# A change to a kernel

A Trainium2 kernel in raw Bass. Each change is traced through the code before it is run; then its result is given, and at the end why.

## The inputs

From the reference program:

~~~python
kernel_name = 'mk_xattn_ffn_d1_seqx_r4_a8d2b6'
~~~

The reference program's inputs, by name, type and shape:

~~~text
x: float32 [16, 256, 256]
ctx_1024: float32 [16, 77, 256]
L0_xattn_w_q: float32 [256, 256]
L0_xattn_b_q: float32 [256]
L0_xattn_w_k: float32 [256, 256]
L0_xattn_b_k: float32 [256]
L0_xattn_w_v: float32 [256, 256]
L0_xattn_b_v: float32 [256]
L0_xattn_w_o: float32 [256, 256]
L0_xattn_b_o: float32 [256]
L0_ffn_router_w: float32 [256, 8]
L0_ffn_gate_w: float32 [8, 256, 1024]
L0_ffn_up_w: float32 [8, 256, 1024]
L0_ffn_down_w: float32 [8, 1024, 256]
~~~

## The kernel

This version passes the check below. Parts that the changes do not touch are left out, as marked.

~~~python
from contextlib import ExitStack
import numpy as np
import concourse.bass as bass
from concourse import mybir
from concourse.alu_op_type import AluOpType as ALU
F32 = mybir.dt.float32
F16 = mybir.dt.float16
I32 = mybir.dt.int32
U32 = mybir.dt.uint32
ACT = mybir.ActivationFunctionType
AX = mybir.AxisListType
P = 128
B, S, D = 16, 256, 256
KS = 77
H, DK = 16, 16
E, F = 8, 1024
T = B * S
KC = D // P
NT = S // P
FC = F // P
HG = 4
UNITS = NT * H // HG
VW = DK + 1
# ... lines 24 to 28 left out
PAD = 2 * TS
REGION = T + PAD
RW = D + E + 1
WCOLS = 3 * KC * F
PIECE = 512
PIECES = WCOLS // PIECE
# ... lines 35 to 41 stand in the diff
LOW = -3.0e38
class At:
    def __init__(self, plus, reg=None, times=0):
        self.plus, self.reg, self.times = plus, reg, times
    def __add__(self, n):
        return At(self.plus + n, self.reg, self.times)
    def __sub__(self, n):
        return self + (-n)
    def value(self, per, k=0):
        n = per * self.plus + k
        return n if self.reg is None else self.reg * (per * self.times) + n
def after(eng, sem, value):
    if not isinstance(value, int) or value > 0:
        eng.wait_ge(sem, value)
def apart(eng, passed):
    eng.sem_inc(passed, 1)
def build(nc, x, ctx_t, w_q, b_q, w_k, b_k, w_v, b_v, w_o, b_o, router_w, gate_w, up_w, down_w, out):
# ... lines 59 to 61 left out
    with ExitStack() as stack:
# ... lines 63 to 66 left out
        def sem(name):
            return stack.enter_context(nc.semaphore(name))
        ident = sb("ident", [P, P])
        ident16 = sb("ident16", [P, P], F16)
        before = sb("before", [P, P], F16)
        ones16 = sb("ones16", [P, P], F16)
        minus16 = sb("minus16", [P, P], F16)
        head_mask = sb("head_mask", [P, P // DK], F16)
# ... lines 75 to 79 left out
        w_stage = sb("w_stage", [P, 4, KC, D])
        w_hi = sb("w_hi", [P, 4, KC, D], F16)
        w_lo = sb("w_lo", [P, 4, KC, D], F16)
        r_stage = sb("r_stage", [P, KC, E])
        r_hi = sb("r_hi", [P, KC, E], F16)
        r_lo = sb("r_lo", [P, KC, E], F16)
# ... lines 86 to 88 left out
        bk32 = sb("bk32", [P, KC])
        bv = sb("bv", [KS, D])
        bv32 = sb("bv32", [KS, D])
        bo = sb("bo", [P, D])
        xin = sb("xin", [P, NT, D])
        xn = sb("xn", [P, NT, D])
# ... lines 95 to 100 left out
        xt_hi = sb("xt_hi", [P, KC, S], F16)
        xt_lo = sb("xt_lo", [P, KC, S], F16)
        q_hi = sb("q_hi", [P, 2, KC, S], F16)
        q_lo = sb("q_lo", [P, 2, KC, S], F16)
        cx = sb("cx", [P, KC, KS])
        cx_hi = sb("cx_hi", [P, KC, KS], F16)
        cx_lo = sb("cx_lo", [P, KC, KS], F16)
        k_full = sb("k_full", [P, KC, KS])
        v_full = sb("v_full", [KS, D])
        k_parts = sb("k_parts", [P, 2, KC, KS], F16)
        k_diag = sb("k_diag", [P, 2, 2, KC, P // DK, KS], F16)
        v_parts = sb("v_parts", [KS, 2, 2, H, VW], F16)
        row_max = sb("row_max", [P, 2, HG])
        probs = sb("probs", [P, 2, HG, KS])
        pt_hi = sb("pt_hi", [KS, 2, HG * P], F16)
        pt_lo = sb("pt_lo", [KS, 2, HG * P], F16)
        inv_sum = sb("inv_sum", [P, H])
        att = sb("att", [P, NT, D])
        at_hi = sb("at_hi", [P, KC, S], F16)
        at_lo = sb("at_lo", [P, KC, S], F16)
        xres = sb("xres", [P, NT, D])
        x2 = sb("x2", [P, NT, D])
        x2n = sb("x2n", [P, NT, D])
        x2t = sb("x2t", [P, KC, 2, S], F16)
# ... lines 125 to 129 left out
        both16 = sb("both16", [P, NT, E], F16)
# ... lines 131 to 150 left out
        e_hi = sb("e_hi", [P, 2, WCOLS], F16)
        e_lo = sb("e_lo", [P, 2, WCOLS], F16)
        raw = sb("raw", [P, 2, RW])
        tail_in = sb("tail_in", [P, 2, E + 1])
        xg = sb("xg", [P, KC, 2, TS], F16)
        g_act = sb("g_act", [P, 2, 512])
        h_full = sb("h_full", [P, 2, 512])
        h_hi = sb("h_hi", [P, FC, TS], F16)
        h_lo = sb("h_lo", [P, FC, TS], F16)
        w_row = sb("w_row", [P, 2])
        tok_row = sb("tok_row", [P, 2], U32)
        y_sb = sb("y_sb", [P, 2, D])
# ... lines 163 to 173 stand in the diff
        ps_xt = [banks[6 + c][:, 0:TS].bitcast(F16).rearrange("p (l s) -> p l s", l=2) for c in range(KC)]
        passed = sem("passed")
        w_in = sem("w_in")
        r_in = sem("r_in")
        e_in = sem("e_in")
# ... lines 179 to 183 left out
        x_in = sem("x_in")
        xres_in = sem("xres_in")
        cx_in = sem("cx_in")
        xn_ready = sem("xn_ready")
        xt_turned = sem("xt_turned")
        xt_hi_ready = sem("xt_hi_ready")
        xt_lo_ready = sem("xt_lo_ready")
        q_made = sem("q_made")
        q_hi_ready = sem("q_hi_ready")
        q_lo_ready = sem("q_lo_ready")
        cx_hi_ready = sem("cx_hi_ready")
# ... lines 195 to 202 stand in the diff
        exp_ready = sem("exp_ready")
        p_turned = sem("p_turned")
        pt_hi_ready = sem("pt_hi_ready")
        p_rest = sem("p_rest")
# ... lines 207 to 217 left out
        x_summed = sem("x_summed")
        x2_summed = sem("x2_summed")
        ln = sem("ln")
        x2n_ready = sem("x2n_ready")
# ... lines 222 to 234 left out
        slots_ready = sem("slots_ready")
        row_hi_ready = sem("row_hi_ready")
        row_ready = sem("row_ready")
# ... lines 238 to 266 left out
        def batches(eng, body):
            for first in range(STAGES):
                body(*[At(first - stage) if first >= stage else None for stage in range(STAGES)])
            with eng.Fori(0, (B - STAGES) // 2) as k:
                for odd in range(2):
                    body(*[At(STAGES + odd - stage, k, 2) for stage in range(STAGES)])
            for first in range(B, B + STAGES - 1):
                body(*[At(first - stage) if first - stage < B else None for stage in range(STAGES)])
        def unit(c, b, a, u):
            at, v = (c, u + UNITS) if u < 0 else (b, u) if u < UNITS else (a, u - UNITS)
            return (at, v) if at else None
        def low_done(eng, i, u):
            back, v = divmod(u, UNITS)
            on_act = v in LOW_ON_ACT
            done = [w for w in range(v + 1) if (w in LOW_ON_ACT) == on_act]
            per = len(LOW_ON_ACT) if on_act else UNITS - len(LOW_ON_ACT)
            after(eng, lo_by_act if on_act else lo_by_dve, i.value(per, per * back + len(done)))
        def of_act(u):
            return len([w for w in LOW_ON_ACT if w <= u])
# ... lines 286 to 293 left out
        def _(sp):
            for n, w in enumerate((w_q, w_k, w_v, w_o)):
                sp.dma_start(w_stage[:, n, :, :], w.rearrange("(c p) e -> p c e", p=P)).then_inc(w_in, 16)
            sp.dma_start(xin[:], x_tiles[0]).then_inc(x_in, 16)
# ... lines 298 to 300 left out
            sp.dma_start(bv[:], b_v.partition_broadcast(KS)).then_inc(r_in, 16)
# ... lines 302 to 305 left out
            def load_a(j):
                after(sp, xn_ready, j.value(NT))
                sp.dma_start(xin[:], x_tiles[bass.ds(j.value(1), 1)].rearrange("a p t d -> p (a t) d")).then_inc(x_in, 16)
                after(sp, cx_lo_ready, j.value(1))
                sp.dma_start(cx[:], ctx_t[bass.ds(j.value(1), 1)].rearrange("a (c p) k -> p (a c) k", p=P)).then_inc(cx_in, 16)
            def store_c(j):
                after(sp, x2_ready, j.value(1, 1))
                sp.dma_start(out_tiles[bass.ds(j.value(1), 1)].rearrange("a p t d -> p (a t) d"), x2[:]).then_inc(x2_out, 16)
# ... lines 314 to 318 left out
            with sp.Fori(0, B - 3) as k:
# ... lines 320 to 322 left out
            for j in range(B - 3, B):
                store_c(At(j))
                if j + 1 < B:
                    load_c(At(j + 1))
            def pad_expert(e):
                at = sp.value_load(pad_i[0:1, bass.ds(e, 1)], min_val=0, max_val=E * REGION - PAD)
                for half in range(PAD // TS):
                    sp.dma_start(rows_dram[bass.ds(at + half * TS, TS), :].rearrange("(s p) w -> p s w", p=P),
                                 pads[:]).then_inc(pad_out, 16)
            sp.wait_ge(tables_ready, 5)
            sp.wait_ge(scattered, SCATTER * B)
# ... lines 334 to 350 left out
            sp.wait_ge(x2_out, 16 * B)
# ... lines 352 to 354 left out
        def _(pe):
            def three(dst, a_hi, a_lo, b_hi, b_lo, chunks):
                for c in range(chunks):
                    pe.matmul(dst, a_hi(c), b_hi(c), start=c == 0, stop=False)
                    pe.matmul(dst, a_hi(c), b_lo(c), start=False, stop=False)
                    mm = pe.matmul(dst, a_lo(c), b_hi(c), start=False, stop=c == chunks - 1)
# ... lines 361 to 380 stand in the diff
                for m in range(KC):
                    mm = three(ps_a[:, m * S:(m + 1) * S],
                               lambda c: w_hi[:, 0, c, m * P:(m + 1) * P], lambda c: w_lo[:, 0, c, m * P:(m + 1) * P],
                               lambda c: xt_hi[:, c, :], lambda c: xt_lo[:, c, :], KC)
                mm.then_inc(q_made, 1)
            def score(i, par, u):
                t, v = divmod(u, UNITS // NT)
# ... lines 388 to 394 stand in the diff
                      lambda c: q_hi[:, par, m, t * P:(t + 1) * P], lambda c: q_lo[:, par, m, t * P:(t + 1) * P],
                      lambda c: keys[0], lambda c: keys[1], 1).then_inc(s_made, 1)
            def turn_probs(i, u):
                after(pe, exp_ready, i.value(UNITS, u + 1))
                low_done(pe, i, u - 2)
                for h in range(HG):
                    mm = pe.matmul(ps_probs[u % 2][0:KS, h * P:(h + 1) * P], probs[:, u % 2, h, :], ident[:], is_transpose=True,
                                   start=h == 0, stop=h == HG - 1)
                mm.then_inc(p_turned, 1)
            def take_high(i, u):
                after(pe, pt_hi_ready, i.value(UNITS, u + 1))
                pe.matmul(ps_probs[u % 2][0:KS, :], minus16[0:KS, 0:KS], pt_hi[:, u % 2, :],
                          start=False, stop=True, skip_group_check=True).then_inc(p_rest, 1)
# ... lines 408 to 414 stand in the diff
                for g in range(HG):
                    h = v * HG + g
                    mm = three(ps_att[:, h * VW:(h + 1) * VW],
                               lambda c: pt_hi[:, u % 2, g * P:(g + 1) * P], lambda c: pt_lo[:, u % 2, g * P:(g + 1) * P],
                               lambda c: v_parts[:, par, 0, h, :], lambda c: v_parts[:, par, 1, h, :], 1)
                mm.then_inc(pv_made, 1)
            def turn_att(j):
                after(pe, att_ready, j.value(NT, NT))
                after(pe, x2_ready, j.value(1))
                for t in range(NT):
                    for c in range(KC):
                        mm = pe.transpose(ps_c[:, c * S + t * P:c * S + (t + 1) * P], att[:, t, c * P:(c + 1) * P], ident[:])
                mm.then_inc(at_turned, 1)
            def project_o(j):
                after(pe, at_lo_ready, j.value(1, 1))
                for t in range(NT):
                    mm = three(ps_c[:, t * D:(t + 1) * D],
# ... lines 432 to 440 stand in the diff
                        for t in range(NT):
                            mm = pe.transpose(ps_x2t[:, c, l, t * P:(t + 1) * P],
                                              parts[:, t, l * D + c * P:l * D + (c + 1) * P], ident16[:])
                mm.then_inc(x2_turned, 1)
            def router(r):
                after(pe, x2t_ready, r.value(1, 1))
                for t in range(NT):
                    mm = three(ps_logits[:, t, :],
# ... lines 449 to 451 left out
            def ranks(r):
                after(pe, both_ready, r.value(1, 1))
                pe.matmul(ps_ranks[0], before[:], both16[:, 0, :], start=True, stop=True)
                pe.matmul(ps_ranks[1], before[:], both16[:, 1, :], start=True, stop=False)
                pe.matmul(ps_ranks[1], ones16[:], both16[:, 0, :], start=False, stop=True)
                pe.matmul(ps_ranks[2], ones16[:], both16[:, 0, :], start=True, stop=False)
                pe.matmul(ps_ranks[2], ones16[:], both16[:, 1, :], start=False, stop=True).then_inc(ranks_made, 1)
# ... lines 459 to 476 stand in the diff
                        if at:
                            stage(at)
            batches(pe, body)
            def turn_rows(g):
                pe.wait_ge(raw_in, g * 16 + 16)
                parts = raw[:, :, 0:D].bitcast(F16)
                for c in range(KC):
                    for s in range(2):
                        for l in range(2):
                            mm = pe.transpose(ps_xt[c][:, l, s * P:(s + 1) * P],
                                              parts[:, s, l * D + c * P:l * D + (c + 1) * P], ident16[:])
                mm.then_inc(xg_turned, 1)
            def gate_up(g, parity, s):
# ... lines 490 to 494 left out
                for k in range(2):
                    f = 2 * s + k
                    for m, dst in ((0, ps_gate[s % 2]), (1, ps_up[s % 2])):
                        at = lambda c: m * KC * F + c * F + f * P
                        mm = three(dst[:, k * TS:(k + 1) * TS],
                                   lambda c: e_hi[:, parity, at(c):at(c) + P], lambda c: e_lo[:, parity, at(c):at(c) + P],
                                   lambda c: xg[:, c, 0, :], lambda c: xg[:, c, 1, :], KC)
                mm.then_inc(gu_made, 1)
            def down(g, parity, s):
# ... lines 504 to 506 left out
                for k in range(2):
                    f = 2 * s + k
                    at = 2 * KC * F + f * D
                    for half in range(2):
                        lhs = [h[:, f, half * P:(half + 1) * P] for h in (h_hi, h_lo)]
                        rhs = [w[:, parity, at:at + D] for w in (e_hi, e_lo)]
                        pe.matmul(ps_y[half][:, 0:D], lhs[0], rhs[0], start=f == 0, stop=False)
                        pe.matmul(ps_y[half][:, 0:D], lhs[0], rhs[1], start=False, stop=False)
                        mm = pe.matmul(ps_y[half][:, 0:D], lhs[1], rhs[0], start=False, stop=f == FC - 1)
# ... lines 516 to 539 left out
        def _(act):
# ... lines 541 to 546 left out
            def split_x(j):
                after(act, xt_turned, j.value(1, 1))
                after(act, q_made, j.value(1))
                act.activation(xt_hi[:].rearrange("p c s -> p (c s)"), ps_a[:], ACT.Copy).then_inc(xt_hi_ready, 1)
            def split_q(j, par):
                after(act, q_made, j.value(1, 1))
                after(act, s_made, j.value(UNITS, -UNITS))
                for m in range(KC):
                    act.activation(q_hi[:, par, m, :], ps_a[:, m * S:(m + 1) * S], ACT.Identity,
                                   bias=bq32[:, m:m + 1]).then_inc(q_hi_ready, 1)
# ... lines 557 to 559 left out
            def split_probs(i, u):
                after(act, p_turned, i.value(UNITS, u + 1))
                after(act, pv_made, i.value(UNITS, u - 1))
                act.activation(pt_hi[:, u % 2, :], ps_probs[u % 2][0:KS, :], ACT.Copy).then_inc(pt_hi_ready, 1)
            def split_att(j):
                after(act, at_turned, j.value(1, 1))
                after(act, o_made, j.value(1))
                act.activation(at_hi[:].rearrange("p c s -> p (c s)"), ps_c[:], ACT.Copy).then_inc(at_hi_ready, 1)
            def copy_x2(r):
                after(act, x2_turned, r.value(1, 1))
                act.activation(x2t[:].rearrange("p c l s -> p (c l s)"), ps_x2t[:].rearrange("p c l s -> p (c l s)"),
                               ACT.Copy).then_inc(x2t_ready, 1)
            def router_exp(r):
                after(act, shift_ready, r.value(1, 1))
                act.activation(expl[:], expl[:], ACT.Exp, scale=1.0 / WS).then_inc(expl_ready, 1)
            def low_probs(i, u):
                after(act, p_rest, i.value(len(LOW_ON_ACT), of_act(u)))
                act.activation(pt_lo[:, u % 2, :], ps_probs[u % 2][0:KS, :], ACT.Copy).then_inc(lo_by_act, 1)
            def norm(j, which, src, dst, used, per, ready, m):
                after(act, ln, m.value(LN_STEPS, LN_STEPS))
                after(act, used, j.value(per))
                for t in range(NT):
                    at = which * NT + t
                    act.activation(dst[:, t, :], src[:, t, :], ACT.Identity, bias=ln_bias[:, at:at + 1],
# ... lines 584 to 602 stand in the diff
            batches(act, body)
            def split_weights(e, parity, n):
                cols = slice(n * PIECE, (n + 1) * PIECE)
                act.activation(e_hi[:, parity, cols], e_stage[:, cols], ACT.Copy, scale=WS).then_inc(e_hi_ready, 1)
            act.wait_ge(e_in, 48)
# ... lines 608 to 640 left out
        def _(dve):
            def twos(ap):
                return ap.unsqueeze(2)
            for n in range(4):
                dve.wait_ge(w_hi_ready, n + 1)
                dve.scalar_tensor_tensor(w_lo[:, n, :, :].rearrange("p c e -> p (c e)"),
                                         w_stage[:, n, :, :].rearrange("p c e -> p (c e)"), WS,
                                         w_hi[:, n, :, :].rearrange("p c e -> p (c e)"), ALU.mult, ALU.subtract).then_inc(w_lo_ready, 1)
            dve.wait_ge(w_hi_ready, 5)
            dve.scalar_tensor_tensor(r_lo[:], r_stage[:], WS, r_hi[:], ALU.mult, ALU.subtract).then_inc(w_lo_ready, 1)
            dve.wait_ge(r_in, 80)
            for full, scaled in ((bq, bq32), (bk, bk32), (bv, bv32)):
                dve.tensor_scalar(scaled[:], full[:], WS, None, ALU.mult).then_inc(bias_ready, 1)
# ... lines 654 to 658 left out
            def sum_x(j, which, src, come, per, ready):
                after(dve, come, j.value(per, per))
                for t in range(NT):
                    ins = dve.bn_stats(ln_stats[:, which * NT + t, :], src[:, t, :])
                ins.then_inc(ready, 1)
            def statistics(m, n, c):
# ... lines 665 to 667 left out
                def step(ins):
                    nonlocal done
                    ins.then_inc(ln, 1)
# ... lines 671 to 673 left out
                if n:
                    after(dve, x_summed, n.value(1, 1))
# ... lines 676 to 678 left out
                for at in range(2 * NT)[cols]:
                    ins = dve.bn_aggr(ln_mv[:, at, :], ln_stats[:, at, :])
                step(ins)
                yield
                settle()
                step(dve.tensor_scalar(var, mv[:, :, 1], EPS, None, ALU.add))
# ... lines 685 to 689 left out
                if n:
                    after(dve, xn_ready, n.value(NT))
                if c:
                    after(dve, x2n_ready, c.value(NT))
                step(dve.tensor_scalar(rstd.bitcast(I32), tmp.bitcast(I32), -1.0, float(RSQRT_SEED), ALU.mult, ALU.add))
                for _ in range(3):
                    yield
                    settle()
                    step(dve.tensor_tensor(tmp, rstd, rstd, ALU.mult))
                    yield
                    settle()
                    step(dve.scalar_tensor_tensor(tmp, tmp, -0.5, var, ALU.mult, ALU.mult))
                    yield
                    settle()
                    step(dve.scalar_tensor_tensor(rstd, tmp, 1.5, rstd, ALU.add, ALU.mult))
                yield
                settle()
                step(dve.scalar_tensor_tensor(bias, mv[:, :, 0], -1.0, rstd, ALU.mult, ALU.mult))
                assert done == LN_STEPS
            def low_x(j):
                after(dve, xt_hi_ready, j.value(1, 1))
                dve.tensor_tensor(xt_lo[:].rearrange("p c s -> p (c s)"), ps_a[:], xt_hi[:].rearrange("p c s -> p (c s)"),
# ... lines 712 to 730 stand in the diff
                    dve.scalar_tensor_tensor(q_lo[:, par, m, :], ps_a[:, m * S:(m + 1) * S], bq32[:, m:m + 1],
                                             q_hi[:, par, m, :], ALU.add, ALU.subtract).then_inc(q_lo_ready, 1)
            def shift(i, u, between):
                after(dve, s_made, i.value(UNITS, u + 1))
                scores = ps_score[u % 2][:, 0:HG * KS].rearrange("p (h k) -> p h k", h=HG)
# ... lines 736 to 739 left out
                dve.tensor_tensor(probs[:, u % 2, :, :], scores, twos(row_max[:, u % 2, :]).broadcast_to([P, HG, KS]),
                                  ALU.subtract).then_inc(shifted, 1)
                between()
            def low_probs(i, u):
                after(dve, pt_hi_ready, i.value(UNITS, u + 1))
                dve.tensor_tensor(pt_lo[:, u % 2, :], ps_probs[u % 2][0:KS, :], pt_hi[:, u % 2, :],
                                  ALU.subtract).then_inc(lo_by_dve, 1)
            def normalize(i, t):
                heads = ps_att[:, 0:H * VW].rearrange("p (h w) -> p h w", h=H)
                after(dve, pv_made, i.value(UNITS, (t + 1) * UNITS // NT))
                dve.reciprocal(inv_sum[:], heads[:, :, DK]).then_inc(inv_ready, 1)
                after(dve, inv_ready, i.value(NT, t + 1))
                after(dve, at_turned, i.value(1))
                dve.tensor_tensor(att[:, t, :].rearrange("p (h w) -> p h w", h=H), heads[:, :, 0:DK],
                                  twos(inv_sum[:]).broadcast_to([P, H, DK]), ALU.mult).then_inc(att_ready, 1)
            def low_att(j):
                after(dve, at_hi_ready, j.value(1, 1))
                dve.tensor_tensor(at_lo[:].rearrange("p c s -> p (c s)"), ps_c[:], at_hi[:].rearrange("p c s -> p (c s)"),
                                  ALU.subtract).then_inc(at_lo_ready, 1)
            def residual(j):
# ... lines 760 to 762 left out
                after(dve, x2n_ready, j.value(NT))
                dve.scalar_tensor_tensor(x2[:].rearrange("p t d -> p (t d)"), ps_c[:], 1.0 / (WS * WS),
                                         xres[:].rearrange("p t d -> p (t d)"), ALU.mult, ALU.add).then_inc(x2_ready, 1)
            def wide(ap):
                return ap.unsqueeze(2).broadcast_to([P, NT, E])
            def route_top(r):
                done = 0
                def step(ins):
                    nonlocal done
                    ins.then_inc(route, 1)
                    done += 1
                def settle():
                    after(dve, route, r.value(ROUTE, done))
                after(dve, logits_made, r.value(1, 1))
                apart(dve, passed)
                for t in range(NT):
                    ins = dve.max(top[:, t, :], ps_logits[:, t, :])
                step(ins)
                yield
                settle()
                dve.tensor_tensor(expl[:], ps_logits, wide(top[:, :, 0]), ALU.subtract).then_inc(shift_ready, 1)
                apart(dve, passed)
                for t in range(NT):
                    ins = dve.max_index(top_at[:, t, :], top[:, t, :], ps_logits[:, t, :])
                step(ins)
                yield
                settle()
                step(dve.tensor_tensor(pick[:], expert_f[:].unsqueeze(1).unsqueeze(2).broadcast_to([P, NT, 2, E]),
                                       top_at[:, :, 0:2].unsqueeze(3).broadcast_to([P, NT, 2, E]), ALU.is_equal))
                yield
                settle()
                dve.tensor_tensor(both16[:], pick[:, :, 0, :], pick[:, :, 1, :], ALU.add).then_inc(both_ready, 1)
            def combine_weights(r, par):
                after(dve, expl_ready, r.value(1, 1))
                done = 0
                def step(ins):
                    nonlocal done
                    ins.then_inc(route_w, 1)
                    done += 1
                step(dve.tensor_reduce(prob_sum[:], expl[:], AX.X, ALU.add))
                yield
                after(dve, route_w, r.value(3, done))
                step(dve.reciprocal(prob_inv[:], prob_sum[:]))
                yield
                after(dve, route_w, r.value(3, done))
                after(dve, both_ready, r.value(1, 1))
                step(dve.tensor_tensor(weight[:], both16[:], wide(prob_inv[:]), ALU.mult))
                yield
                after(dve, route_w, r.value(3, done))
                after(dve, row_ready, r.value(2, 2))
                dve.tensor_tensor(rows[:, par, :, D:D + E], weight[:], expl[:], ALU.mult).then_inc(cw_ready, 1)
            def take_slots(r, par):
                after(dve, ranks_made, r.value(1, 1))
                done = 0
                def step(ins):
                    nonlocal done
                    ins.then_inc(route_s, 1)
                    done += 1
                def settle():
                    after(dve, route_s, r.value(4, done))
                step(dve.tensor_tensor(slot[:], ps_rank_pair, next_row[:].unsqueeze(1).broadcast_to([P, NT, E]), ALU.add))
                yield
                settle()
                step(dve.tensor_tensor(next_row[:], ps_ranks[NT], next_row[:], ALU.add))
                yield
                settle()
                step(dve.tensor_tensor(slot_of[:], pick[:], slot[:].unsqueeze(2).broadcast_to([P, NT, 2, E]), ALU.mult))
                yield
                settle()
                step(dve.tensor_reduce(slot_f[:], slot_of[:], AX.X, ALU.add))
                yield
                settle()
                dve.tensor_copy(slot_u[:, par, :, :], slot_f[:]).then_inc(slots_ready, 1)
            def body(n, a, b, c, r, z):
                m = n or (c and c + 3)
                under_way = []
                def between():
                    for chain in under_way:
                        next(chain, None)
                def finish(chain):
                    for _ in chain:
# ... lines 844 to 860 stand in the diff
                    for at, stage in extra.get(u, []):
                        if at:
                            stage(at)
                            between()
                    if (at := unit(c, b, a, u - 1)) and at[1] not in LOW_ON_ACT:
                        low_probs(*at)
                        between()
                while under_way:
                    under_way = [chain for chain in under_way if next(chain, False) is None]
            batches(dve, body)
            dve.wait_ge(slots_ready, B)
            done = 0
            def step(ins):
                nonlocal done
                ins.then_inc(counted, 1)
# ... lines 876 to 878 left out
            step(dve.tensor_tensor(count_f[:], next_row[0:1, :], count_f[:], ALU.subtract))
            step(dve.tensor_scalar(tiles_f[:], count_f[:], float(TS - 1), 1.0 / TS, ALU.add, ALU.mult))
            step(dve.tensor_scalar(tiles_f[:], tiles_f[:], (TS - 1) / (2.0 * TS), 2.0, ALU.subtract, ALU.max))
# ... lines 882 to 888 left out
            for by in (1, 2, 4):
                step(dve.tensor_copy(dst[:, 0:by], src[:, 0:by]))
                step(dve.tensor_tensor(dst[:, by:E], src[:, by:E], src[:, 0:E - by], ALU.add))
                src, dst = dst, src
            dve.tensor_copy(base_i[:], src[:]).then_inc(tables_ready, 1)
            step(dve.tensor_scalar(rest_f[:], tiles_g[:], -1.0, None, ALU.add))
            dve.tensor_copy(rest_i[:], rest_f[:]).then_inc(tables_ready, 1)
            dve.tensor_tensor(last_i[:], src[:], rest_f[:], ALU.add).then_inc(tables_ready, 1)
            dve.wait_ge(tables_ready, 5)
            def low_weights(e, parity, n):
                cols = slice(n * PIECE, (n + 1) * PIECE)
                dve.wait_ge(e_hi_ready, e * PIECES + (n + 1))
                dve.scalar_tensor_tensor(e_lo[:, parity, cols], e_stage[:, cols], WS, e_hi[:, parity, cols],
                                         ALU.mult, ALU.subtract).then_inc(e_lo_ready, 1)
# ... lines 903 to 906 left out
            def h_step(g, s):
# ... lines 908 to 913 left out
                dve.scalar_tensor_tensor(h_full[:, s % 2, :], ps_up[s % 2][:], H_DOWN, g_act[:, s % 2, :],
                                         ALU.mult, ALU.mult).then_inc(h_ready, 1)
                dve.wait_ge(h_hi_ready, g * STEPS + (s + 1))
                dve.tensor_tensor(h_lo[:, 2 * s:2 * s + 2, :].rearrange("p f t -> p (f t)"), h_full[:, s % 2, :],
                                  h_hi[:, 2 * s:2 * s + 2, :].rearrange("p f t -> p (f t)"), ALU.subtract).then_inc(h_lo_ready, 1)
            def take_rows(g):
                dve.tensor_copy(tail_in[:], raw[:, :, D:RW]).then_inc(raw_free, 1)
# ... lines 921 to 924 left out
            def tile(g, e, parity, prepare):
# ... lines 926 to 937 left out
                for half in range(2):
                    dve.tensor_scalar(y_sb[:, half, :], ps_y[half][:, 0:D], w_row[:, half:half + 1], 8.0 / WS,
                                      ALU.mult, ALU.mult).then_inc(y_ready, 1)
# ... lines 941 to 946 left out
        def _(pool):
# ... lines 948 to 951 left out
            pool.memset(head_mask[:], 1.0).then_inc(const_base, 1)
# ... lines 953 to 962 left out
            pool.affine_select(out=head_mask[:], in_=head_mask[:], compare_op=ALU.is_ge, fill=0.0, base=0,
                               pattern=[[-DK, P // DK]], channel_multiplier=1).then_inc(const_base, 1)
            pool.wait_ge(const_base, 7)
            pool.affine_select(out=head_mask[:], in_=head_mask[:], compare_op=ALU.is_ge, fill=0.0, base=DK - 1,
                               pattern=[[DK, P // DK]], channel_multiplier=-1).then_inc(const_ready, 1)
# ... lines 968 to 972 left out
            for par in range(2):
                pool.memset(v_parts[:, par, 0, :, DK:VW], 1.0).then_inc(ones_set, 1)
                pool.memset(v_parts[:, par, 1, :, DK:VW], 0.0).then_inc(ones_set, 1)
            pool.wait_ge(const_ready, 10)
            pool.wait_ge(ones_set, 4)
            pool.dma_start(out[T:T + TS, :].rearrange("(s p) d -> p s d", p=P), pads[:, :, 0:D]).then_inc(added, 16)
            def split_cx(j):
                after(pool, cx_in, j.value(16, 16))
                after(pool, kv_made, j.value(1))
                apart(pool, passed)
                pool.tensor_copy(cx_hi[:], cx[:]).then_inc(cx_hi_ready, 1)
                after(pool, cx_hi_ready, j.value(1, 1))
# ... lines 985 to 1001 stand in the diff
            def make_rows(j, par):
                after(pool, x2n_ready, j.value(NT, NT))
                after(pool, scattered, j.value(SCATTER, -SCATTER))
                parts = rows[:, par, :, 0:D].bitcast(F16)
                apart(pool, passed)
                pool.tensor_copy(parts[:, :, 0:D], x2n[:]).then_inc(row_hi_ready, 1)
                pool.tensor_copy(rows[:, par, :, RW - 1].bitcast(I32), token_i[:]).then_inc(row_ready, 1)
                after(pool, row_hi_ready, j.value(1, 1))
                after(pool, row_ready, j.value(2, 1))
                pool.tensor_tensor(parts[:, :, D:2 * D], x2n[:], parts[:, :, 0:D], ALU.subtract).then_inc(row_ready, 1)
                pool.tensor_scalar(token_i[:], token_i[:], float(S), None, ALU.add).then_inc(token_ready, 1)
                after(pool, token_ready, j.value(1, 1))
            def scatter(r, par):
                after(pool, row_ready, r.value(2, 2))
                after(pool, cw_ready, r.value(1, 1))
                after(pool, slots_ready, r.value(1, 1))
                apart(pool, passed)
                for t in range(NT):
                    for k in range(2):
# ... lines 1021 to 1030 stand in the diff
                    scatter(z, z.plus % 2)
                if b:
                    add_bias(b)
            pool.wait_ge(r_in, 80)
            batches(pool, body)
            pool.wait_ge(x2_out, 16 * B)
            pool.wait_ge(tables_ready, 5)
            def tiles(e, parity, first, n):
                with pool.Fori(0, n) as j:
# ... lines 1040 to 1042 left out
                    for half in range(2):
                        pool.wait_ge(y_ready, g * 2 + (half + 2))
                        apart(pool, passed)
                        pool.indirect_dma_start(out, bass.IndirectOffsetOnAxis(tok_row[:, half:half + 1], 0),
                                                y_sb[:, half, :], None, compute_op=ALU.add).then_inc(added, 16)
            experts(pool, tiles)
def kernel(**inputs):
# ... lines 1050 to 1054 left out
    arrays = {
        "x": np.ascontiguousarray(g["x"].reshape(T, D)),
# ... lines 1057 to 1067 left out
    args.append(nc.dram_tensor("out_0", (T + TS, D), F32, kind="ExternalOutput").ap())
    build(nc, *args)
    result = run_bass_kernel_spmd(nc, [arrays], core_ids=[0])
    return result.results[0]["out_0"][0:T].reshape(B, S, D)
~~~

## The check

Each version is built for the chip and then run in the instruction-level simulator with its race detector on. The run must end, and the outputs must be finite and agree with the reference within bounds. A version can fail by a data race, a semaphore race, a deadlock, NaN or inf, wrong values, a read of memory that it has not written, or a refusal by the build. The simulator fills memory that was never written with NaN and refuses most reads of bytes that still belong to an earlier tile.

## Change 1, to the kernel above

~~~diff
--- before.py
+++ after.py
@@ -35,7 +35,7 @@
 STEPS = FC // 2
 RSQRT_SEED = 0x5F3759DF
 LN_STEPS = 1 + 3 + 9 + 1
-LOW_ON_ACT = (0, 2, 3, 4, 6, 7)
+LOW_ON_ACT = (1, 2, 3, 4, 5, 6)
 ROUTE = 3
 STAGES = 6
 SCATTER = 2 * NT * 16
@@ -163,11 +163,11 @@
         banks = [bank(f"bank{n}") for n in range(8)]
         ps_score = [banks[0], banks[1]]
         ps_probs = [banks[2], banks[3]]
-        ps_att, ps_a, ps_kv, ps_c = banks[4:8]
-        ps_logits = ps_kv[:, 0:NT * E].rearrange("p (t e) -> p t e", t=NT)
-        ps_ranks = [ps_kv[:, (NT + n) * E:(NT + n + 1) * E] for n in range(NT + 1)]
-        ps_rank_pair = ps_kv[:, NT * E:2 * NT * E].rearrange("p (t e) -> p t e", t=NT)
-        ps_x2t = ps_kv[:].bitcast(F16).rearrange("p (c l s) -> p c l s", c=KC, l=2)
+        ps_att, ps_a, ps_r, ps_c = banks[4:8]
+        ps_logits = ps_r[:, 0:NT * E].rearrange("p (t e) -> p t e", t=NT)
+        ps_ranks = [ps_r[:, (NT + n) * E:(NT + n + 1) * E] for n in range(NT + 1)]
+        ps_rank_pair = ps_r[:, NT * E:2 * NT * E].rearrange("p (t e) -> p t e", t=NT)
+        ps_x2t = ps_r[:].bitcast(F16).rearrange("p (c l s) -> p c l s", c=KC, l=2)
         ps_gate = [banks[0], banks[1]]
         ps_up = [banks[2], banks[3]]
         ps_y = [banks[4], banks[5]]
@@ -195,8 +195,10 @@
         cx_lo_ready = sem("cx_lo_ready")
         kv_made = sem("kv_made")
         kv_full = sem("kv_full")
-        kv_part = sem("kv_part")
-        kd_ready = sem("kd_ready")
+        k_part = sem("k_part")
+        v_part = sem("v_part")
+        kd_hi_ready = sem("kd_hi_ready")
+        kd_lo_ready = sem("kd_lo_ready")
         s_made = sem("s_made")
         max_ready = sem("max_ready")
         shifted = sem("shifted")
@@ -361,20 +363,19 @@
                 return mm
             def turn_x(j):
                 after(pe, xn_ready, j.value(NT, NT))
-                after(pe, q_lo_ready, j.value(KC))
+                after(pe, kv_full, j.value(KC + 1, KC + 1))
                 for t in range(NT):
                     for c in range(KC):
                         mm = pe.transpose(ps_a[:, c * S + t * P:c * S + (t + 1) * P], xn[:, t, c * P:(c + 1) * P], ident[:])
                 mm.then_inc(xt_turned, 1)
             def project_kv(j):
                 after(pe, cx_lo_ready, j.value(1, 1))
-                after(pe, kv_full, j.value(KC + 1))
-                after(pe, slots_ready, j.value(1, -3))
+                after(pe, q_lo_ready, j.value(KC))
                 for m in range(KC):
-                    three(ps_kv[:, m * KS:(m + 1) * KS],
+                    three(ps_a[:, m * KS:(m + 1) * KS],
                           lambda c: w_hi[:, 1, c, m * P:(m + 1) * P], lambda c: w_lo[:, 1, c, m * P:(m + 1) * P],
                           lambda c: cx_hi[:, c, :], lambda c: cx_lo[:, c, :], KC)
-                three(ps_kv[0:KS, KC * KS:KC * KS + D], lambda c: cx_hi[:, c, :], lambda c: cx_lo[:, c, :],
+                three(ps_a[0:KS, KC * KS:KC * KS + D], lambda c: cx_hi[:, c, :], lambda c: cx_lo[:, c, :],
                       lambda c: w_hi[:, 2, c, :], lambda c: w_lo[:, 2, c, :], KC).then_inc(kv_made, 1)
             def project_q(j):
                 after(pe, xt_lo_ready, j.value(1, 1))
@@ -388,7 +389,8 @@
                 m, half = divmod(v, 2)
                 if u == 0:
                     after(pe, q_lo_ready, i.value(KC, KC))
-                    after(pe, kd_ready, i.value(1, 1))
+                    after(pe, kd_hi_ready, i.value(1, 1))
+                    after(pe, kd_lo_ready, i.value(1, 1))
                 after(pe, shifted, i.value(UNITS, u - 1))
                 keys = [k_diag[:, par, l, m, half * HG:(half + 1) * HG, :].rearrange("p h k -> p (h k)") for l in range(2)]
                 three(ps_score[u % 2][:, 0:HG * KS],
@@ -408,7 +410,7 @@
             def weigh_values(i, par, u):
                 t, v = divmod(u, UNITS // NT)
                 if u == 0:
-                    after(pe, kv_part, i.value(4, 4))
+                    after(pe, v_part, i.value(2, 2))
                 if v == 0:
                     after(pe, att_ready, i.value(NT, t))
                 low_done(pe, i, u)
@@ -432,9 +434,9 @@
                                lambda c: at_hi[:, c, t * P:(t + 1) * P], lambda c: at_lo[:, c, t * P:(t + 1) * P],
                                lambda c: w_hi[:, 3, c, :], lambda c: w_lo[:, 3, c, :], KC)
                 mm.then_inc(o_made, 1)
-            def turn_x2(r, par, a):
+            def turn_x2(r, par):
                 after(pe, row_ready, r.value(2, 2))
-                after(pe, kv_full, a.value(KC + 1, KC + 1) if a else (KC + 1) * B)
+                after(pe, slots_ready, r.value(1))
                 parts = rows[:, par, :, 0:D].bitcast(F16)
                 for c in range(KC):
                     for l in range(2):
@@ -459,18 +461,19 @@
             pe.wait_ge(const_ready, 10)
             pe.wait_ge(w_lo_ready, 5)
             def body(n, a, b, c, r, z):
-                extra = {0: [(a, project_kv)],
+                extra = {0: [(z, ranks)],
                          1: [(a, turn_x), (c, turn_att)],
-                         3: [(c, project_o), (r, lambda r: turn_x2(r, r.plus % 2, a))],
-                         4: [(a, project_q), (r, router)],
-                         6: [(r, ranks)]}
+                         3: [(c, project_o)],
+                         4: [(r, lambda r: turn_x2(r, r.plus % 2)), (a, project_q)],
+                         5: [(r, router)],
+                         7: [(n, project_kv)]}
                 for u in range(UNITS):
+                    if at := unit(c, b, a, u + 2):
+                        score(at[0], at[0].plus % 2, at[1])
                     if (at := unit(c, b, a, u - 1)) and at[1] in LOW_ON_ACT:
                         take_high(*at)
                     if at := unit(c, b, a, u - 2):
                         weigh_values(at[0], at[0].plus % 2, at[1])
-                    if at := unit(c, b, a, u + 2):
-                        score(at[0], at[0].plus % 2, at[1])
                     if b:
                         turn_probs(b, u)
                     for at, stage in extra.get(u, []):
@@ -584,19 +587,19 @@
                                    scale=ln_rstd[:, at:at + 1]).then_inc(ready, 1)
             def body(n, a, b, c, r, z):
                 m = a or (r and r + 3)
-                extra = {0: [(a, lambda j: norm(j, 0, xin, xn, xt_turned, 1, xn_ready, m)),
-                             (r, lambda j: norm(j, 1, x2, x2n, row_ready, 2, x2n_ready, m))],
-                         1: [(a, split_x), (c, split_att)],
-                         3: [(r, copy_x2)],
-                         4: [(a, lambda j: split_q(j, j.plus % 2))],
-                         6: [(r, router_exp)]}
+                extra = {0: [(a, lambda j: norm(j, 0, xin, xn, xt_turned, 1, xn_ready, m))],
+                         1: [(r, lambda j: norm(j, 1, x2, x2n, row_ready, 2, x2n_ready, m)), (a, split_x)],
+                         2: [(c, split_att)],
+                         4: [(r, copy_x2)],
+                         5: [(a, lambda j: split_q(j, j.plus % 2))],
+                         7: [(r, router_exp)]}
                 for u in range(UNITS):
+                    if b:
+                        split_probs(b, u)
                     if (at := unit(c, b, a, u - 1)) and at[1] in LOW_ON_ACT:
                         low_probs(*at)
                     if at := unit(c, b, a, u + 1):
                         exponentials(*at)
-                    if b:
-                        split_probs(b, u)
                     for at, stage in extra.get(u, []):
                         if at:
                             stage(at)
@@ -712,19 +715,18 @@
                                   ALU.subtract).then_inc(xt_lo_ready, 1)
             def full_kv(j):
                 after(dve, kv_made, j.value(1, 1))
-                after(dve, kv_part, j.value(4))
+                after(dve, k_part, j.value(2))
+                after(dve, v_part, j.value(2))
                 for m in range(KC):
-                    dve.tensor_scalar(k_full[:, m, :], ps_kv[:, m * KS:(m + 1) * KS], bk32[:, m:m + 1], None,
+                    dve.tensor_scalar(k_full[:, m, :], ps_a[:, m * KS:(m + 1) * KS], bk32[:, m:m + 1], None,
                                       ALU.add).then_inc(kv_full, 1)
-                dve.tensor_tensor(v_full[:], ps_kv[0:KS, KC * KS:KC * KS + D], bv32[:], ALU.add).then_inc(kv_full, 1)
+                dve.tensor_tensor(v_full[:], ps_a[0:KS, KC * KS:KC * KS + D], bv32[:], ALU.add).then_inc(kv_full, 1)
             def spread_keys(j, par):
-                after(dve, kv_part, j.value(4, 4))
+                after(dve, k_part, j.value(2, 2))
                 heads = P // DK
-                for l in range(2):
-                    ins = dve.tensor_tensor(k_diag[:, par, l], k_parts[:, l].unsqueeze(2).broadcast_to([P, KC, heads, KS]),
-                                            head_mask[:].unsqueeze(1).unsqueeze(3).broadcast_to([P, KC, heads, KS]),
-                                            ALU.mult)
-                ins.then_inc(kd_ready, 1)
+                dve.tensor_tensor(k_diag[:, par, 0], k_parts[:, 0].unsqueeze(2).broadcast_to([P, KC, heads, KS]),
+                                  head_mask[:].unsqueeze(1).unsqueeze(3).broadcast_to([P, KC, heads, KS]),
+                                  ALU.mult).then_inc(kd_hi_ready, 1)
             def low_q(j, par):
                 after(dve, q_hi_ready, j.value(KC, KC))
                 for m in range(KC):
@@ -844,17 +846,16 @@
                         pass
                 def start(chain):
                     under_way.append(chain)
-                top_chain = route_top(r) if r else iter(())
-                extra = {0: [],
-                         1: [(c, lambda j: normalize(j, 1)), (a, full_kv)],
+                slots_chain = take_slots(z, z.plus % 2) if z else None
+                extra = {0: [(a, full_kv), (z, lambda j: start(combine_weights(j, j.plus % 2)))],
+                         1: [(c, lambda j: normalize(j, 1)), (z, lambda j: start(slots_chain))],
                          2: [(a, low_x), (c, low_att)],
-                         3: [(n, lambda j: sum_x(j, 0, xin, x_in, 16, x_summed)), (a, lambda j: spread_keys(j, j.plus % 2))],
+                         3: [(n, lambda j: sum_x(j, 0, xin, x_in, 16, x_summed)),
+                             (a, lambda j: spread_keys(j, j.plus % 2))],
                          4: [(c, residual), (c, lambda j: sum_x(j, 1, x2, x2_ready, 1, x2_summed)),
                              (m, lambda j: start(statistics(j, n, c)))],
-                         5: [(a, lambda j: low_q(j, j.plus % 2)), (r, lambda j: start(top_chain)),
-                             (b, lambda j: normalize(j, 0))],
-                         6: [(r, lambda j: finish(top_chain)), (r, lambda j: start(combine_weights(j, j.plus % 2)))],
-                         7: [(r, lambda j: start(take_slots(j, j.plus % 2)))]}
+                         5: [(a, lambda j: low_q(j, j.plus % 2)), (b, lambda j: normalize(j, 0))],
+                         6: [(z, lambda j: finish(slots_chain)), (r, lambda j: start(route_top(j)))]}
                 for u in range(UNITS):
                     if at := unit(c, b, a, u + 1):
                         shift(*at, between)
@@ -985,17 +986,24 @@
                 pool.tensor_tensor(cx_lo[:], cx[:], cx_hi[:], ALU.subtract).then_inc(cx_lo_ready, 1)
             def split_kv(j, par):
                 after(pool, kv_full, j.value(KC + 1, KC + 1))
-                after(pool, kd_ready, j.value(1))
+                after(pool, kd_hi_ready, j.value(1))
+                after(pool, kd_lo_ready, j.value(1))
                 apart(pool, passed)
-                pool.tensor_copy(k_parts[:, 0, :, :], k_full[:]).then_inc(kv_part, 1)
+                pool.tensor_copy(k_parts[:, 0, :, :], k_full[:]).then_inc(k_part, 1)
                 after(pool, pv_made, j.value(UNITS, -UNITS))
                 v_heads = v_full[:].rearrange("k (h w) -> k h w", h=H)
                 apart(pool, passed)
-                pool.tensor_copy(v_parts[:, par, 0, :, 0:DK], v_heads).then_inc(kv_part, 1)
-                after(pool, kv_part, j.value(4, 2))
-                pool.tensor_tensor(k_parts[:, 1, :, :], k_full[:], k_parts[:, 0, :, :], ALU.subtract).then_inc(kv_part, 1)
-                pool.tensor_tensor(v_parts[:, par, 1, :, 0:DK], v_heads, v_parts[:, par, 0, :, 0:DK], ALU.subtract).then_inc(kv_part, 1)
-                after(pool, kv_part, j.value(4, 4))
+                pool.tensor_copy(v_parts[:, par, 0, :, 0:DK], v_heads).then_inc(v_part, 1)
+                after(pool, k_part, j.value(2, 1))
+                pool.tensor_tensor(k_parts[:, 1, :, :], k_full[:], k_parts[:, 0, :, :], ALU.subtract).then_inc(k_part, 1)
+                after(pool, v_part, j.value(2, 1))
+                pool.tensor_tensor(v_parts[:, par, 1, :, 0:DK], v_heads, v_parts[:, par, 0, :, 0:DK], ALU.subtract).then_inc(v_part, 1)
+            def spread_keys(j, par):
+                after(pool, k_part, j.value(2, 2))
+                heads = P // DK
+                pool.tensor_tensor(k_diag[:, par, 1], k_parts[:, 1].unsqueeze(2).broadcast_to([P, KC, heads, KS]),
+                                   head_mask[:].unsqueeze(1).unsqueeze(3).broadcast_to([P, KC, heads, KS]),
+                                   ALU.mult).then_inc(kd_lo_ready, 1)
             def add_bias(j):
                 after(pool, xres_in, j.value(16, 16))
                 pool.tensor_tensor(xres[:], xres[:], bo[:].unsqueeze(1).broadcast_to([P, NT, D]), ALU.add).then_inc(xb_ready, 1)
@@ -1021,10 +1029,12 @@
                         pool.indirect_dma_start(rows_dram, bass.IndirectOffsetOnAxis(slot_u[:, par, t, k:k + 1], 0),
                                                 rows[:, par, t, :], None).then_inc(scattered, 16)
             def body(n, a, b, c, r, z):
+                if a:
+                    split_kv(a, a.plus % 2)
                 if r:
                     make_rows(r, r.plus % 2)
                 if a:
-                    split_kv(a, a.plus % 2)
+                    spread_keys(a, a.plus % 2)
                 if n:
                     split_cx(n)
                 if z:
~~~

### Trace

1. Hunks in order.
- `LOW_ON_ACT` becomes 1..6, leaving units 0 and 7 to DVE.
- Bank 6 is renamed `ps_r`.
- `kv_part` splits into `k_part`/`v_part`, and `kd_ready` into `kd_hi_ready`/`kd_lo_ready`.
- PE: `turn_x` and `project_kv` swap waits, and k/v go to `ps_a` (bank 5). `score` and `weigh_values` take the new names. `turn_x2` waits on `slots_ready`. `ranks` moves to u=0 for z, `turn_x2` to 4, `router` to 5 and `project_kv(n)` to 7. `score` becomes first in the unit.
- ACT: `norm(r)` moves to 1, `split_att` 2, `copy_x2` 4, `split_q` 5, `router_exp` 7. `split_probs` becomes first.
- DVE: `full_kv` moves to u=0, and its `spread_keys` makes only the high half. `combine_weights` and `take_slots` run for z, and `route_top(r)` starts at 6.
- Pool: order becomes `split_kv`, `make_rows`, `spread_keys`, `split_cx`. The low key half is made here.

2. Low-part counts. UNITS = 2*16/4 = 8, with six units on ACT and two on DVE. For `low_done(pe, i, -2)`, divmod gives back -1, v=6, and 6*(-1)+6 = 0. For -1, v=7, `done`=[0,7], and 2*(-1)+2 = 0. Batch 0 therefore waits on nothing, and batch i waits on 6i or 2i. For unit 4, `of_act(4)`=4, matching four `take_high` increments (1,2,3,4). The counts agree.

3. Bank 5. Batch j: `project_kv(j)` runs at u=7 while n=j and waits `q_lo_ready` 2j, so both `low_q` reads of j-1 are done; `low_q` had waited `q_hi_ready`, so ACT's reads are done too. Next body, `full_kv(j)` reads after `kv_made` j+1. `turn_x(j)` waits `kv_full` 3j+3, all three reads. `project_q` waits `xt_lo_ready`, which follows `split_x`. For j=0 the waits are 0, 3 and 1. Columns: 2*77+256 = 410 of 512. The three k/v groups run one after another, so a later `start` clearing bits does not harm a finished group (the Trainium skill's PSUM page: bits clear, not data). The ring is closed at every handover.

4. Bank 6. Is `turn_x2(r)` writing the whole bank while ranks or logits of z are being read? It waits `slots_ready` r, set by the last `take_slots(z)` step after settled reads of both rank regions. Logits of z were read before `both_ready`, for which `ranks(z)` waited on the same PE queue. `router(r)` waits `x2t_ready`, after ACT's copy. `ranks` starts clear only bits beside finished logits. The removed `kv_full` wait guarded k/v data that is no longer in this bank.

5. Does PE at u=4 wait on slots that DVE completes only at u=6, behind PE work? DVE stages before `low_q` at u=5 need scores up to unit 6, made at the start of PE u=4, before `turn_x2`. The slots chain has five advances: after its start at u=1, after `low_probs(0)`, then at u=2 two in `shift` and one after `low_x`. It ends before `low_q`. In body 17 (b,c,r,z): start, low 0, two in shift at 2, `low_att`, five again, before `normalize(b,0)` at u=5, which needs PE u=5. In body 18 nothing between needs PE u≥4. In body 19 (r=15, z=14), `finish(slots_chain)` at u=6 waits only `ranks_made`, from PE u=0. In body 20 only z remains and the same holds. No cycle.

6. Shared DVE buffers across batches. Can `route_top(r)` overwrite `pick`, `both16` or `expl` too early? `finish(slots_chain)` precedes the start, and `slot_of` is settled, so `pick` is free. For `both16`/`expl` the tightest case is body 19: `combine_weights(14)` advances at u=0 (reduce), u=1 (reciprocal), after `finish` at u=6 (weight), then after the start of `route_top` (final multiply) just before the first route step. `expl` is rewritten at route step 2 and `both16` at step 4. The write follows the read on DVE, which is strict FIFO, and route step 2 settles on a later DVE instruction. PE's read of `both16` ended before `ranks_made`, which the slots chain waited for. No overwrite.

7. `slot_u[par]` when slots finish ahead of the combine's `row_ready` wait (body 19): is scatter(z-2) done? `ranks_made(z)` follows `both_ready`, logits, `x2t_ready` and `turn_x2(z)`, which waited `row_ready` 2z+2. `make_rows(z)` waited scattered SCATTER*(z-1), that is, batches through z-2. Closed by that chain.

8. Keys. Pool's `spread_keys` reads `k_parts[:,1]` after `k_part` 2j+2, so both halves are written. It writes `k_diag[par,1]`, last read by scores of j-2; earlier in Pool order `split_kv` waited `pv_made` 8(j-1), and PE matmuls complete in order. DVE writes the high half after its shifts waited for those scores. `split_kv(j+1)` waits both kd semaphores before rewriting `k_parts`. `head_mask` is finished under `const_ready` 10. Operands are SBUF fp16 with three free dims, the form DVE used; no PSUM operand appears on Pool.

9. Values. `v_part` gets two increments per batch; the second waits 2j+1, PE waits 2j+2, and `full_kv` waits 2j for both names before rewriting `k_full` and `v_full`. All increments of each name come from Pool alone, so no foreign increment can meet a wait.

10. Pool progress. `split_kv(a)` needs DVE u=0 and PE u=1 (unit 7 of c). `make_rows(r)` needs ACT u=1 `norm`, whose statistics ended in the previous body. `spread_keys` then frees PE u=6 `score(a,0)`. `split_cx(n)` frees PE u=7 and waits `kv_made` n, from the previous body. `scatter(z)` waits DVE, which step 5 lets run. Part of the SP loop is left out; its calls are not changed by the diff.

11. PE/ACT order. PE u: `score(u+2)` needs shift(u), issued by DVE in u-1. `take_high(u-1)` needs ACT's split of u-1. `turn_probs(u)` needs exp(u) from ACT u-1 and the low part of u-2. ACT u then gets `p_turned(u)`, `p_rest(u-1)` and shift(u+1), the last needing `score(u+1)` from PE u-1. At u=2, low 0 comes from DVE u=1 after `normalize(c,1)`, which needs PE u=1. At PE u=6, `score(a,0)` waits `low_q`, fed by ACT u=5, which needs PE only through u=5. At u=7 `router_exp` needs only a DVE chain step, driven by shift or the final while loop. `ranks` at next u=0 needs `both_ready`, drained there as well. No cycle.

12. Moved norm. `norm(r)` at u=1 still waits `ln` and `row_ready`. `statistics` waits `x2n_ready` 2c, the norms through c-1, before rewriting rstd, and `residual` waits it before rewriting `x2`. Closed.

13. Weighing. No fault was found. The riskiest new access is `turn_x2` over all of bank 6, closed by `after(pe, slots_ready, r.value(1))`; next is `both16`/`expl` in body 19, closed by chain order. The forecast is a pass, with residual doubt in the left-out lines.

Verdict before the run: it passes the check (chance of passing: 86 in 100).

### Result

The version passed the check.

## Why change 1 passed

A near version deadlocked:

~~~text
DeadlockException: Deadlock detected!
simulate(): machine quiescent with 52 timeline(s) still parked — deadlock:
  core 0 I-126: parked on SemWait { wait: SyncWait { sync_type: semaphore, id: 168, ant_name: Some("tables_ready"), wait_mode: sem_ge_imm, wait_value: Some(5), wait_reg: None }, receive_overhead_ns: 0 }
  core 0 I-2740: parked on SemWait { wait: SyncWait { sync_type: semaphore, id: 162, ant_name: Some("slots_ready"), wait_mode: sem_ge_imm, wait_value: Some(15), wait_reg: None }, receive_overhead_ns: 29 }
~~~

From that version to this one:

~~~diff
--- before.py
+++ after.py
@@ -842,8 +842,12 @@
                     for chain in under_way:
                         next(chain, None)
+                def finish(chain):
+                    for _ in chain:
+                        pass
                 def start(chain):
                     under_way.append(chain)
+                slots_chain = take_slots(z, z.plus % 2) if z else None
                 extra = {0: [(a, full_kv), (z, lambda j: start(combine_weights(j, j.plus % 2)))],
-                         1: [(c, lambda j: normalize(j, 1)), (z, lambda j: start(take_slots(j, j.plus % 2)))],
+                         1: [(c, lambda j: normalize(j, 1)), (z, lambda j: start(slots_chain))],
                          2: [(a, low_x), (c, low_att)],
                          3: [(n, lambda j: sum_x(j, 0, xin, x_in, 16, x_summed)),
@@ -852,5 +856,5 @@
                              (m, lambda j: start(statistics(j, n, c)))],
                          5: [(a, lambda j: low_q(j, j.plus % 2)), (b, lambda j: normalize(j, 0))],
-                         6: [(r, lambda j: start(route_top(j)))]}
+                         6: [(z, lambda j: finish(slots_chain)), (r, lambda j: start(route_top(j)))]}
                 for u in range(UNITS):
                     if at := unit(c, b, a, u + 1):
~~~

The easiest break is the tail body with only r=15 and z=14 live. PE's `turn_x2(15)` holds at `after(pe, slots_ready, r.value(1))`, which is 15, and the fifteenth increment is the last of five segments of `take_slots(14)`. DVE has no `shift`, `low_x`, `low_att`, `residual` or `statistics` there, so few `between()` calls advance the chain.

In the near version the chain gets segment 1 at u=1. At u=6 `start(route_top(j))` joins `under_way`, and the next `between()` issues the chain's segment 2 and then the first step of `route_top(15)`. That step waits `logits_made` 16, which needs `router(15)`, behind `turn_x2(15)` on PE. Segments 3 to 5 sit behind it in DVE's in-order queue, so the cycle closes.

`(z, lambda j: finish(slots_chain))` before the start of `route_top` issues segments 2 to 5 first.

The message's `slots_ready` wait of 15 fits. It is likely PE's, since Pool's `scatter(14)` would stop earlier at `cw_ready` 15. The `tables_ready` wait of 5 is likely a downstream one, SP's. The message prints two of 52 and names no engine. The deciding rule, program order on DVE against a wait on PE, comes from the code; the Trainium skill's strict FIFO supports it.

The trace in hindsight. Step 5 decided it, by placing `finish(slots_chain)` in the body with r=15 and z=14 ahead of anything that needs `router(15)`. One phrase there is false: `finish` "waits only `ranks_made`". That wait was issued with segment 1 at u=1; segments 2 to 5 wait `route_s` at 57 to 60, met by DVE's own earlier steps. The verdict is unaffected. Its conclusion that the chain ends in time holds, though lines of `shift` are left out. Step 10 rests partly on the left-out SP loop. Step 13 ranks the bank 6 access as riskiest; the near run shows the progress of the chain was the nearer risk. The pass settles the deadlock doubt in the simulator; nothing here was run on a chip.

To carry over. When a wait moves to a semaphore that an interleaved generator chain raises, count the chain's advances in the tail bodies where most stages are absent. Check that its last segment is issued before any instruction on that queue that depends on the waiting engine's work behind that wait.
